# A change to a kernel

A Trainium2 kernel in raw Bass. Each change is traced through the code before it is run; then its result is given, and at the end why.

## The inputs

From the reference program:

~~~python
kernel_name = 'mk_seq_postln_d1_jaxref_r8_30e129'
~~~

The reference program's inputs, by name, type and shape:

~~~text
L0_attn_x: float32 [16, 512, 128]
L0_attn_w_qkv: float32 [128, 384]
L0_attn_b_qkv: float32 [384]
L0_attn_w_proj: float32 [128, 128]
L0_attn_b_proj: float32 [128]
L0_ffn_attn_nw: float32 [128]
L0_ffn_attn_nb: float32 [128]
L0_ffn_wg: float32 [128, 8]
L0_ffn_inter_w: float32 [8, 128, 512]
L0_ffn_inter_b: float32 [8, 512]
L0_ffn_output_w: float32 [8, 512, 128]
L0_ffn_output_b: float32 [8, 128]
L0_ffn_res_inter_w: float32 [128, 512]
L0_ffn_res_inter_b: float32 [512]
L0_ffn_res_output_w: float32 [512, 128]
L0_ffn_res_output_b: float32 [128]
L0_ffn_res_coef: float32 [128, 2]
~~~

## The kernel

This version passes the check below. Parts that the changes do not touch are left out, as marked.

~~~python
from contextlib import ExitStack
import concourse.bass as bass
from concourse import mybir
F32 = mybir.dt.float32
F32R = mybir.dt.float32r
BF16 = mybir.dt.bfloat16
U32 = mybir.dt.uint32
ALU = mybir.AluOpType
ACT = mybir.ActivationFunctionType
AX = mybir.AxisListType
# ... lines 11 to 17 stand in the diff
    IC = I // P
    S = NB * T
    CAP = max(4, -(-S // E))
# ... lines 21 to 28 stand in the diff
            .then_inc(steps, 1)
        ve.tensor_tensor(mom[:, :, 2], stats[:, :, 1], stats[:, :, 4], ALU.subtract).then_inc(steps, 1)
# ... lines 31 to 33 left out
        ve.scalar_tensor_tensor(var[:], mom[:, :, 1], 1.0 / D, var[:], ALU.mult, ALU.add).then_inc(steps, 1)
    with ExitStack() as ctx:
        def sb(name, shape, dt=F32):
            return ctx.enter_context(nc.sbuf_tensor(name, shape, dt))
        def sem(name):
            return ctx.enter_context(nc.semaphore(name))
        res_loaded = sem("res_loaded")
        vecs = sb("vecs", [P, 4 + NG + IC + E * IC + E])
        at = 4 + NG
        b_q, b_v, ln_w, ln_b = (vecs[:, n:n + 1] for n in range(4))
        gc_w = vecs[:, 4:at]
# ... lines 45 to 56 left out
        expo = sb("expo", [P, 3 * J])
        aH = sb("aH", [P, D], F32R)
        aL = sb("aL", [P, D], F32R)
        c_z = sb("c_z", [P, 1])
# ... lines 61 to 85 stand in the diff
        wiL_ready = sem("wiL_ready")
        woL_ready = sem("woL_ready")
        sT_done = sem("sT_done")
        NT = E * TPE
        slots_t = slots_dram.rearrange("(t p j) d -> p t (j d)", p=P, j=J)
        inter_v = inter_w.rearrange("e d i -> d e i")
        output_v = output_w.rearrange("e (c p) d -> p e c d", p=P)
        e_out = sb("e_out", [P, 2, J, D])
        e_stored = [sem(f"e_stored{i}") for i in range(2)]
        xH = sb("xH", [P, 2, T], F32R)
        xL = sb("xL", [P, 2, T], F32R)
        h2 = sb("h2", [P, 2, IC, T])
        r_early = sb("r_early", [P, 2, T])
        xH_ready = sem("xH_ready")
        xL_ready = sem("xL_ready")
        in2_done = sem("in2_done")
        h2_ready = sem("h2_ready")
        out2_done = sem("out2_done")
        r_kept = sem("r_kept")
        y1_ready = sem("y1_ready")
        def wait(eng, s, n):
            if not isinstance(n, int) or n > 0:
                eng.wait_ge(s, n)
        EARLY = 2
# ... lines 110 to 121 stand in the diff
            wait(pe, h2_ready, IC * (b - 1) + c + 1)
            q = slice(c * P, (c + 1) * P)
            pe.matmul(psum[c][:], resH[:, q], xH[:, u], start=True, stop=False)
            pe.matmul(psum[c][:], resL[:, q], xH[:, u], start=False, stop=False)
            pe.matmul(psum[c][:], resH[:, q], xL[:, u], start=False, stop=True).then_inc(in2_done, 1)
# ... lines 127 to 131 left out
        def res_down(pe, b, u, k, j):
# ... lines 133 to 137 left out
            R = psum[4 + k][:, j * D:(j + 1) * D]
            for c in range(IC):
                if j == 0:
                    pe.wait_ge(h2_ready, IC * b + c + 1)
                mm = pe.matmul(R, h2[:, u, c, j * P:(j + 1) * P], res_out[:, c], start=False,
                               stop=(c == IC - 1), skip_group_check=True)
            if j == J - 1:
                mm.then_inc(out2_done, 1)
        def res_keep(act, b):
            act.wait_ge(out2_done, b + 1)
            act.activation(r_early[:, b], psum[4 + b][:], ACT.Copy).then_inc(r_kept, 1)
        def load_weights(sp, e, w):
            wait(sp, wiL_ready, e - 1)
            sp.dma_start(wi_in[:, w], inter_v[:, bass.ds(e, 1)]).then_inc(wi_loaded[w], 16)
            wait(sp, woL_ready, e - 1)
# ... lines 153 to 167 stand in the diff
                return c1.enter_context(nc.sbuf_tensor(name, shape, dt))
            def sem1(name):
                return c1.enter_context(nc.semaphore(name))
# ... lines 171 to 190 left out
            r1 = sb1("r1", [P, 2, J, D])
# ... lines 192 to 196 left out
            nb = sb1("nb", [P, 2, J])
# ... lines 198 to 206 left out
            cg = sb1("cg", [P, 2, J])
            lsel = sb1("lsel", [P, J, E])
# ... lines 209 to 215 stand in the diff
            prep_mm = sem1("prep_mm")
            prep_w = sem1("prep_w")
# ... lines 218 to 241 left out
            nb_ready = sem1("nb_ready")
            s_ready = sem1("s_ready")
# ... lines 244 to 250 stand in the diff
            gex_ready = sem1("gex_ready")
            rank_done = sem1("rank_done")
# ... lines 253 to 257 left out
            def real(b):
                return not isinstance(b, int) or 0 <= b < NB
            def schedule(eng, step):
                for i in range(NB + LAST):
                    step(i, i % 2)
            with nc.Block() as block:
                @block.sync
                def _(sp):
                    def load_xt(b, u):
                        wait(sp, xtL_ready, b - 1)
                        sp.dma_start(xt_in[:, u], x_T[:, bass.ds(b * T, T)]).then_inc(xt_loaded[u], 16)
                    def load_x(b, u):
                        wait(sp, xb_ready, b - 1)
                        wait(sp, pv_done, b - 1)
# ... lines 272 to 274 left out
                    sp.dma_start(w_raw[:].rearrange("p n d -> p (n d)"), w_attn).then_inc(w_loaded, 16)
                    load_xt(0, 0)
                    load_xt(1, 1)
                    load_x(0, 0)
# ... lines 279 to 306 stand in the diff
                    load_tile(sp, 1, 1)
                @block.tensor
                def _(pe):
# ... lines 310 to 326 left out
                    def values(b, u, blocks):
# ... lines 328 to 331 left out
                        for k in blocks:
                            mm = pe.matmul(psum[6][:], x_in[:, u, k], probT[:, u, k], start=(k == 0), stop=(k == J - 1))
                        if blocks[-1] == J - 1:
                            mm.then_inc(pv_done, 1)
                    def rank(b, u):
                        pe.wait_ge(mask_ready, b + 1)
                        pe.wait_ge(gate_step, GS * b + 1)
                        R = psum[7][:, 0:J * E].rearrange("p (j e) -> p j e", j=J)
# ... lines 340 to 344 left out
                        for k in range(J - 1):
                            mm = pe.matmul(R[:, k + 1:J], ident_b[:],
                                           maskb[:, u, k:k + 1, :].broadcast_to([P, J - 1 - k, E]),
                                           start=False, stop=(k == J - 2), skip_group_check=True)
                        mm.then_inc(rank_done, 1)
# ... lines 350 to 355 left out
                    def turn_xn(b, u):
# ... lines 357 to 363 stand in the diff
                            pe.wait_ge(prob_ready, J * b + j + 1)
                            wait(pe, probT_ready, J * b + j - 1)
                            for k in range(J):
                                mm = pe.transpose(psum[4 + j % 2][:, k * P:(k + 1) * P],
                                                  prob[:, j, k * P:(k + 1) * P], ident)
                            mm.then_inc(t_done, 1)
                    def out_proj(b, u):
                        pe.wait_ge(oT_ready, b + 1)
                        for j in range(J):
                            mm = pe.matmul(psum[6][:, j * D:(j + 1) * D], oT[:, j * P:(j + 1) * P], w_vp[:],
                                           start=True, stop=True)
                        mm.then_inc(proj_done, 1)
# ... lines 376 to 382 stand in the diff
                    project(0, 0)
                    pe.wait_ge(prep, 10)
                    pe.wait_ge(consts_loaded, 16)
                    def step(i, u):
# ... lines 387 to 426 left out
                @block.scalar
                def _(act):
# ... lines 429 to 434 stand in the diff
                        wait(act, scores_done, J * (b - 1))
                        act.activation(xtH[:, u], xt_in[:, u], ACT.Copy).then_inc(xtH_ready, 1)
                    def z_high(b, u):
                        act.wait_ge(z_done, b + 1)
                        wait(act, scores_done, J * (b - 1))
                        act.activation(zH[:, u], psum[0][:], ACT.Identity, bias=c_z[:]).then_inc(zH_ready, 1)
                    def exps(b, u):
                        for j in range(J):
# ... lines 443 to 446 left out
                            act.activation(prob[:, j], psum[j][:], ACT.Exp, bias=nmax[:, u, j:j + 1],
# ... lines 448 to 458 stand in the diff
                        wait(act, gate_step, GS * (b - 1))
                        act.activation(gex[:, u], lgd[:], ACT.Exp).then_inc(gex_ready, 1)
                    def o_copy(b, u):
                        act.wait_ge(pv_done, b + 1)
                        wait(act, proj_done, b)
# ... lines 464 to 471 stand in the diff
                        act.activation(probT[:, u, :, j * P:(j + 1) * P],
                                       psum[4 + j % 2][:].rearrange("p (k q) -> p k q", k=J), ACT.Copy)\
# ... lines 474 to 478 left out
                    def step(i, u):
                        v = 1 - u
                        if real(i):
                            exps(i, u)
                        if isinstance(i, int) and i == NB + 1:
                            normalise(i - 2, u)
                        if real(i - 3):
                            gate_exp(i - 3, v)
                        if real(i - 2) and not (isinstance(i, int) and i == NB + 1):
                            normalise(i - 2, u)
                        if real(i + 2):
                            x_high(i + 2, u)
                        if real(i - 1):
                            o_copy(i - 1, v)
                        if real(i + 1):
                            z_high(i + 1, v)
                        if real(i - 2):
                            xnT_copy(i - 2, u)
                        if real(i):
# ... lines 498 to 504 stand in the diff
                                res_gelu(act, 0, 0, c)
                        if isinstance(i, int) and i == NB + 1:
                            res_keep(act, 0)
                    schedule(act, step)
# ... lines 509 to 512 left out
                def _(ve):
# ... lines 514 to 516 left out
                    scale = float(D) ** -0.5
                    ve.tensor_scalar(a_f[:], psum[0][:, 0:D], scale, None, ALU.mult).then_inc(prep, 1)
# ... lines 519 to 521 left out
                    ve.tensor_tensor(aL[:], a_f[:], aH[:].bitcast(F32), ALU.subtract).then_inc(prep, 1)
                    ve.wait_ge(prep_mm, 4)
                    ve.tensor_scalar(c_z[:], psum[1][:, 0:1], scale, None, ALU.mult).then_inc(prep, 1)
# ... lines 525 to 527 left out
                    ve.tensor_copy(ident_b[:], ident).then_inc(prep, 1)
# ... lines 529 to 532 left out
                    def z_low(b, u):
                        ve.wait_ge(zH_ready, b + 1)
                        wait(ve, scores_done, J * (b - 1))
                        ve.scalar_tensor_tensor(zL[:, u], psum[0][:], c_z[:], zH[:, u].bitcast(F32),
                                                ALU.add, ALU.subtract).then_inc(zL_ready, 1)
# ... lines 538 to 547 left out
                    def slots_and_coefs(b, u):
                        s0, g0 = SS * b, GS * b
                        R = psum[7][:, 0:J * E].rearrange("p (j e) -> p j e", j=J)
# ... lines 551 to 554 left out
                        ve.tensor_reduce(gsum[:, 0], gex[:, u, :, 0:E], AX.X, ALU.add).then_inc(gate_step, 1)
                        ve.wait_ge(slot_step, s0 + 1)
                        ve.tensor_reduce(loc[:], lsel[:], AX.X, ALU.add).then_inc(slot_step, 1)
                        ve.tensor_reduce(gsum[:, 1], gex[:, u, :, E:NG], AX.X, ALU.add).then_inc(gate_step, 1)
# ... lines 559 to 564 left out
                        ve.scalar_tensor_tensor(slo[:, 1], loc[:], float(CAP), slo[:, 0], ALU.is_lt, ALU.mult)\
                            .then_inc(slot_step, 1)
                        ve.wait_ge(gate_step, g0 + 10)
# ... lines 568 to 576 stand in the diff
                        ve.wait_ge(gate_step, GS * (b + 1))
                        ve.scalar_tensor_tensor(coefs(b, 2), loc[:], float(CAP), cg[:, u], ALU.is_lt, ALU.mult)\
# ... lines 579 to 583 left out
                    def x_norm(b, u):
# ... lines 585 to 588 left out
                        for j in range(J):
                            ve.scalar_tensor_tensor(r1[:, u, j], psum[6][:, j * D:(j + 1) * D], rinv[:, j:j + 1],
                                                    xb[:, u, j], ALU.mult, ALU.add).then_inc(r1_ready, 1)
                        wait(ve, mom_step, MS * b)
                        for j in range(J):
                            ve.wait_ge(r1_ready, J * b + j + 1)
                            ve.bn_stats(stats[:, j], r1[:, u, j]).then_inc(stats_ready, 1)
# ... lines 596 to 646 left out
                    ve.tensor_tensor(bias_lo[:], bias_raw[:], bias_hi[:].bitcast(F32), ALU.subtract).then_inc(prep_w, 1)
# ... lines 648 to 650 left out
                    ve.scalar_tensor_tensor(bias_sum[:], bias_hi[:].bitcast(F32), cst[0:2, 0:1], bias_lo[:],
                                            ALU.mult, ALU.add).then_inc(prep_w, 1)
                    ve.wait_ge(prep_w, 7)
                    ve.wait_ge(zero_set, 1)
                    ve.tensor_copy(bias_pair[:].rearrange("p j d -> p (j d)"), zero_t[:]).then_inc(prep_w, 1)
                    ve.tensor_copy(ones_pair[:], zero_t[:, 0:P]).then_inc(prep_w, 1)
                    ve.wait_ge(prep_w, 9)
                    ve.tensor_copy(bias_pair[0:2], bias_sum[:].rearrange("p (a d) -> p a d", a=1)
                                   .broadcast_to([2, J, D])).then_inc(prep_w, 1)
                    ve.tensor_copy(ones_pair[0:2], ones_row[:]).then_inc(prep_w, 1)
                    def step(i, u):
                        v = 1 - u
                        if real(i):
                            row_max(i, u, 0)
                            row_max(i, u, 1)
                        if real(i - 2):
                            norm_bias(i - 2, u)
                        if real(i):
                            row_max(i, u, 2)
                            row_max(i, u, 3)
                        if real(i - 3):
                            gate(i - 3, v)
                            slots_and_coefs(i - 3, v)
                        if real(i - 1):
                            row_sums(i - 1, v)
                        if real(i + 1):
                            z_low(i + 1, v)
                        if real(i - 3):
                            slot_coef(i - 3, v)
# ... lines 680 to 686 stand in the diff
                    ve.wait_ge(gate_step, GS * NB)
# ... lines 688 to 693 stand in the diff
                    po.wait_ge(w_loaded, 16 * W_DMAS)
                    po.tensor_copy(bv_b[:], b_v.broadcast_to([P, P])).then_inc(prep_g, 1)
                    po.wait_ge(prep_g, 4)
                    def x_low(b, u):
                        po.wait_ge(xtH_ready, b + 1)
                        wait(po, scores_done, J * (b - 1))
                        po.tensor_tensor(xtL[:, u], xt_in[:, u], xtH[:, u].bitcast(F32), ALU.subtract)\
                            .then_inc(xtL_ready, 1)
                    def x_bias(b, u):
                        po.wait_ge(x_loaded[u], (b // 2 + 1) * 16)
                        wait(po, r1_ready, J * (b - 1))
                        po.tensor_tensor(xb[:, u], x_in[:, u],
                                         b_vp[:].rearrange("p (a d) -> p a d", a=1).broadcast_to([P, J, D]),
                                         ALU.add).then_inc(xb_ready, 1)
                    def factors(b, u):
                        po.wait_ge(vq_ready, 2 * b + 2)
                        wait(po, xn_ready, J * (b - 1))
                        po.tensor_tensor(rs[:, u, 0], vq[:, u, 0], expo[:, 0:J], ALU.pow).then_inc(rs_ready, 1)
                        wait(po, s_ready, b - 1)
# ... lines 713 to 715 left out
                        po.wait_ge(rs_ready, 2 * b + 2)
                        po.tensor_tensor(coef_all[:, bass.ds(b, 1), :, 3], rs[:, u, 1], rs[:, u, 2], ALU.mult)\
# ... lines 718 to 723 stand in the diff
                        if real(i - 2):
                            factors(i - 2, u)
                        if real(i):
                            x_bias(i, u)
                        if real(i + 2):
# ... lines 729 to 739 stand in the diff
            def sem2(name):
                return c2.enter_context(nc.semaphore(name))
            wiH = sb2("wiH", [P, 2, I], F32R)
            wiL = sb2("wiL", [P, 2, I], F32R)
# ... lines 744 to 761 left out
            down_done = sem2("down_done")
# ... lines 763 to 769 stand in the diff
                return not isinstance(e, int) or e < E
            def schedule(eng, step):
                for t in range(NT + 2):
                    step(t, t // 2, t % 4)
# ... lines 774 to 790 stand in the diff
                    def turn(t, k):
# ... lines 792 to 798 stand in the diff
                        if c == 0:
# ... lines 800 to 816 left out
                    def back(t):
                        pe.wait_ge(eT_ready, t + 1)
                        wait(pe, e_ready, t)
                        for j in range(J):
                            mm = pe.transpose(psum[5][:, j * P:(j + 1) * P], eT[:, j * P:(j + 1) * P], ident)
                        mm.then_inc(back_done, 1)
                    turn(0, 0)
                    def step(t, e, k):
                        if real(t + 1):
                            turn(t + 1, (k + 1) % 4)
                        for c in range(IC):
                            if real(t):
                                up(t, e, k, c)
                            if isinstance(t, int) and t == NT:
                                pe.wait_ge(h_ready, IC * (NT - 1) + c + 1)
                                res_up(pe, EARLY, EARLY % 2, c)
                            if real(t - 1):
                                down(t - 1, e if k % 2 else e - 1, (k - 1) % 4, c)
                            if c == 1 and real(t - 2):
                                back(t - 2)
                    schedule(pe, step)
                @block.scalar
                def _(act):
                    def s_norm(t, u):
                        act.wait_ge(sT_done, t + 1)
                        wait(act, sL_ready, t)
                        act.activation(s_f[:], psum[6][:], ACT.Identity, bias=ln_b, scale=ln_w).then_inc(sT_ready, 1)
                    def gelu(t, e, k, c):
                        act.wait_ge(in_done, IC * t + c + 1)
                        wait(act, hL_ready, IC * (t - 1) + c + 1)
                        act.activation(h[:, c], psum[c][:], ACT.Gelu_apprx_tanh,
                                       bias=e_bcol[:, e, c:c + 1]).then_inc(h_ready, 1)
                    def e_bias(t):
                        act.wait_ge(down_done, IC * (t + 1))
                        wait(act, back_done, t)
# ... lines 852 to 858 stand in the diff
                        act.wait_ge(wi_loaded[w], (e // 2 + 1) * 16)
                        wait(act, in_done, IC * TPE * (e - 1))
                        act.activation(wiH[:, w], wi_in[:, w], ACT.Copy).then_inc(wiH_ready, 1)
                    def out_high(e, w):
                        act.wait_ge(wo_loaded[w], (e // 2 + 1) * 16)
                        wait(act, down_done, IC * TPE * (e - 1))
                        act.activation(woH[:, w], wo_in[:, w], ACT.Copy).then_inc(woH_ready, 1)
# ... lines 866 to 868 left out
                    def step(t, e, k):
                        if real(t + 1):
                            s_norm(t + 1, 1 - k % 2)
                        if isinstance(t, int) and t == NT - 1:
                            res_high(act, EARLY, EARLY % 2)
                        if real(t):
                            gelu(t, e, k, 0)
                            if k % 2 == 0 and more(e + 1):
                                in_high(e + 1, 1 - k // 2)
                            if k % 2 == 1 and more(e + 1):
                                out_high(e + 1, 1 - k // 2)
                            gelu(t, e, k, 1)
                        if isinstance(t, int) and t == NT:
                            for c in range(2):
                                res_gelu(act, EARLY, EARLY % 2, c)
                        if real(t - 2):
                            e_copy(t - 2, k % 2)
                        if real(t):
                            gelu(t, e, k, 2)
                            gelu(t, e, k, 3)
                        if isinstance(t, int) and t == NT:
                            res_high(act, EARLY + 1, (EARLY + 1) % 2)
                            for c in range(2, IC):
                                res_gelu(act, EARLY, EARLY % 2, c)
# ... lines 893 to 898 stand in the diff
                        ve.wait_ge(wiH_ready, e + 1)
                        wait(ve, in_done, IC * TPE * (e - 1))
                        ve.tensor_tensor(wiL[:, w], wi_in[:, w], wiH[:, w].bitcast(F32), ALU.subtract)\
# ... lines 902 to 907 left out
                    def s_split(t, u):
# ... lines 909 to 912 left out
                        ve.tensor_tensor(sL[:, u], s_f[:], sH[:, u].bitcast(F32), ALU.subtract).then_inc(sL_ready, 1)
# ... lines 914 to 923 left out
                    def step(t, e, k):
                        if real(t + 1):
                            s_split(t + 1, 1 - k % 2)
                        if isinstance(t, int) and NT - 1 <= t <= NT:
                            res_low(ve, EARLY + t - (NT - 1), (EARLY + t - (NT - 1)) % 2)
                        if real(t):
                            for c in range(IC):
                                h_split(t, k % 2, c)
                                if c == 1 and k % 2 == 0 and more(e + 1):
                                    prepare(e + 1, 1 - k // 2)
                                if c == 1 and k % 2 == 1 and more(e + 1):
                                    prepare_out(e + 1, 1 - k // 2)
                    schedule(ve, step)
        with ExitStack() as c3:
            def sb3(name, shape, dt=F32):
                return c3.enter_context(nc.sbuf_tensor(name, shape, dt))
            def sem3(name):
                return c3.enter_context(nc.semaphore(name))
            moe = sb3("moe", [P, 4, J, D])
            y0 = sb3("y0", [P, 2, J, D])
            y1 = sb3("y1", [P, J, D])
            y2 = sb3("y2", [P, 2, J, D])
# ... lines 946 to 948 left out
            var2 = sb3("var2", [P, J])
# ... lines 950 to 956 stand in the diff
            mom2_step = sem3("mom2_step")
            mean2_ready = sem3("mean2_ready")
            ve2_ready = sem3("ve2_ready")
# ... lines 960 to 965 stand in the diff
            def late(b, first=EARLY):
                return not isinstance(b, int) or first <= b < NB
            def schedule(eng, step):
                for b in range(EARLY, NB + 3):
                    step(b, b % 2, b % 4)
            with nc.Block() as block:
                @block.tensor
                def _(pe):
                    def step(b, u, k):
                        for c in range(IC):
                            if late(b, EARLY + 1):
                                res_up(pe, b, u, c)
                            if late(b - 1):
                                res_down(pe, b - 1, 1 - u, (k - 1) % 4, c)
                    schedule(pe, step)
# ... lines 981 to 987 stand in the diff
                                .then_inc(y0_ready, 1)
                    def step(b, u, k):
                        if real(b - 2) and not (isinstance(b, int) and (b <= EARLY + 2 or b == NB)):
                            weigh(b - 2, u, (k - 2) % 4)
                        for c in range(IC):
                            if late(b, EARLY + 1):
                                res_gelu(act, b, u, c)
                            if c == 1 and isinstance(b, int) and b == EARLY + 2:
                                weigh(1, 1, 1)
                            if c == 1 and isinstance(b, int) and b == NB - 1:
                                weigh(NB - 2, 1 - u, (k - 1) % 4)
                        if late(b + 2):
                            res_high(act, b + 2, u)
                        if isinstance(b, int) and b == EARLY + 1:
                            weigh(0, 0, 0)
                        if isinstance(b, int) and b == EARLY + 2:
                            weigh(2, 0, 2)
# ... lines 1005 to 1029 stand in the diff
                    def total(b, u, k):
                        if isinstance(b, int) and b < EARLY:
# ... lines 1032 to 1035 left out
                        ve.wait_ge(y0_ready, J * (b + 1))
                        wait(ve, y2_ready, J * b)
                        for j in range(J):
                            ve.scalar_tensor_tensor(y1[:, j], r[:, j * D:(j + 1) * D], coef_all[:, b, j, 0:1],
                                                    y0[:, u, j], ALU.mult, ALU.add).then_inc(y1_ready, 1)
# ... lines 1041 to 1047 stand in the diff
                        for j in range(J):
                            ve.wait_ge(y2_ready, J * b + j + 1)
                            ve.bn_stats(st2[:, j], y2[:, u, j]).then_inc(st2_ready, 1)
# ... lines 1051 to 1055 left out
                        ve.tensor_scalar(ve2[:, u], var2[:], LN_EPS, None, ALU.add).then_inc(ve2_ready, 1)
                    def norm(b, u):
# ... lines 1058 to 1060 left out
                        for j in range(J):
                            ve.tensor_scalar(res[:, u, j], y2[:, u, j], mean2[:, u, j:j + 1], rs2[:, u, j:j + 1],
                                             ALU.subtract, ALU.mult).then_inc(res_ready, 1)
                    def step(b, u, k):
                        first = isinstance(b, int) and b <= EARLY + 2
                        if isinstance(b, int) and b == NB:
                            norm(b - 3, 1 - u)
                        if late(b + 2) and first:
                            res_low(ve, b + 2, u)
                        if real(b - 2):
                            total(b - 2, u, (k - 2) % 4)
                        if late(b + 2) and not first:
                            res_low(ve, b + 2, u)
                        if real(b - 3) and not (isinstance(b, int) and b == NB):
                            norm(b - 3, 1 - u)
# ... lines 1076 to 1082 stand in the diff
                                .then_inc(stored[1 - u], 16)
                    schedule(sp, step)
                    for k in range(2):
                        sp.wait_ge(stored[k], 16 * NB // 2)
_OUT = (16, 512, 128)
def kernel(**inputs):
# ... lines 1089 to 1093 left out
    NB, T, D = x.shape
    P_, J = 128, T // 128
    E, _, I = a["ffn_inter_w"].shape
    w = a["attn_w_qkv"]
    c = np.ascontiguousarray
    consts = np.zeros((P_, 2 * P_ + J * E), np.float32)
# ... lines 1100 to 1105 stand in the diff
        "w_attn": c(np.concatenate([w[:, :D].T, w[:, D:2 * D].T, w[:, 2 * D:].T, a["attn_w_proj"]], axis=1)),
        "b_proj": c(a["attn_b_proj"]),
        "small": c(np.concatenate([
            a["attn_b_qkv"][:D, None], a["attn_b_qkv"][2 * D:, None], a["ffn_attn_nw"][:, None],
            a["ffn_attn_nb"][:, None], a["ffn_wg"], a["ffn_res_coef"], a["ffn_res_inter_b"].reshape(I // P_, P_).T,
            a["ffn_inter_b"].reshape(E * (I // P_), P_).T,
            a["ffn_output_b"].T], axis=1)),
# ... lines 1113 to 1119 stand in the diff
            for n, v in arrays.items()}
    out = nc.dram_tensor("out", _OUT, F32, kind="ExternalOutput").ap()
    build(nc, *args.values(), out)
    r = run_bass_kernel_spmd(nc, [arrays], core_ids=[0])
    return r.results[0]["out"]
~~~

## The check

Each version is built for the chip and then run in the instruction-level simulator with its race detector on. The run must end, and the outputs must be finite and agree with the reference within bounds. A version can fail by a data race, a semaphore race, a deadlock, NaN or inf, wrong values, a read of memory that it has not written, or a refusal by the build. The simulator fills memory that was never written with NaN and refuses most reads of bytes that still belong to an earlier tile.

## Change 1, to the kernel above

~~~diff
--- before.py
+++ after.py
@@ -11,7 +11,8 @@
 P = 128
 LN_EPS = 1e-5
 GATE_LN_EPS = 1e-12
-def build(nc, x_tok, x_T, w_attn, b_proj, small, inter_w, output_w, res_w, res_out_w, res_out_b, consts, out):
+def build(nc, x_tok, x_T, w_attn, b_proj, small, inter_w, output_w, res_w, res_out_w, res_out_b, consts, tokens,
+          out):
     NB, T, D = x_tok.shape
     J = T // P
     E, _, I = inter_w.shape
@@ -21,8 +22,10 @@
     TPE = CAP // T
     NG = E + 2
     assert D == P and J == 4 and TPE == 2 and NB % 2 == 0
-    slots_dram = nc.dram_tensor("slots_dram", [S, D], F32).ap()
-    moe_dram = nc.dram_tensor("moe_dram", [S + 1, D], F32).ap()
+    RW = D + 4
+    RING = 6
+    slots_dram = nc.dram_tensor("slots_dram", [S, RW], F32).ap()
+    moe_dram = nc.dram_tensor("moe_dram", [S, D], F32).ap()
     MS = 4
     def moments(ve, stats, mom, var, steps, done):
         ve.tensor_reduce(mom[:, :, 0:2], stats[:].rearrange("p j (h f) -> p j f h", h=2)[:, :, 1:3], AX.X, ALU.add)\
@@ -61,25 +64,24 @@
         w_vp = sb("w_vp", [P, D])
         b_vp = sb("b_vp", [P, D])
         zero_t = sb("zero_t", [P, I])
+        empty_t = sb("empty_t", [P, J, RW])
+        tok_t = sb("tok_t", [P, NB * J], U32)
         resH = sb("resH", [P, I], F32R)
         resL = sb("resL", [P, I], F32R)
         res_out = sb("res_out", [P, IC, D])
         ident = cst[:, 0:P]
         desc = cst[:, 2 * P:2 * P + J * E].rearrange("p (j e) -> p j e", j=J)
-        kept = sb("kept", [P, NB, 2, T])
+        rows = sb("rows", [P, NB, J, RW])
+        kept_T = sb("kept_T", [P, NB, T])
         slot_all = sb("slot_all", [P, NB, J], U32)
         coef_all = sb("coef_all", [P, NB, J, 4])
         psum = [ctx.enter_context(nc.psum_tensor(f"bank{i}", [P, 512], F32)) for i in range(8)]
-        xn_both = sb("xn_both", [P, 2, 2, T])
-        xn = xn_both[:, :, 0].rearrange("p u (j d) -> p u j d", j=J)
-        xnT = xn_both[:, :, 1]
-        slot_i = sb("slot_i", [P, 2, J], U32)
         slot_ready = sem("slot_ready")
-        slot_kept = sem("slot_kept")
         scattered = [sem(f"scattered{i}") for i in range(2)]
+        moe_zeroed = sem("moe_zeroed")
         wi_in = sb("wi_in", [P, 2, I])
         wo_in = sb("wo_in", [P, 2, IC, D])
-        s_in = sb("s_in", [P, 2, J, D])
+        s_in = sb("s_in", [P, RING, J, RW])
         wi_loaded = [sem(f"wi_loaded{i}") for i in range(2)]
         wo_loaded = [sem(f"wo_loaded{i}") for i in range(2)]
         s_loaded = [sem(f"s_loaded{i}") for i in range(2)]
@@ -110,12 +112,11 @@
         assert NB > 4 + EARLY and NB % 4 == 0
         def res_high(act, b, u):
             wait(act, in2_done, IC * (b - 1))
-            act.activation(xH[:, u:u + 1], kept[:, bass.ds(b, 1), 1], ACT.Copy).then_inc(xH_ready, 1)
+            act.activation(xH[:, u], kept_T[:, b], ACT.Copy).then_inc(xH_ready, 1)
         def res_low(ve, b, u):
             ve.wait_ge(xH_ready, b + 1)
             wait(ve, in2_done, IC * (b - 1))
-            ve.tensor_tensor(xL[:, u:u + 1], kept[:, bass.ds(b, 1), 1], xH[:, u:u + 1].bitcast(F32),
-                             ALU.subtract).then_inc(xL_ready, 1)
+            ve.tensor_tensor(xL[:, u], kept_T[:, b], xH[:, u].bitcast(F32), ALU.subtract).then_inc(xL_ready, 1)
         def res_up(pe, b, u, c):
             if c == 0:
                 pe.wait_ge(xL_ready, b + 1)
@@ -153,15 +154,14 @@
             sp.dma_start(wo_in[:, w:w + 1], output_v[:, bass.ds(e, 1)]).then_inc(wo_loaded[w], 16)
         def load_tile(sp, t, u):
             wait(sp, sT_done, t - 1)
-            sp.dma_start(s_in[:, u].rearrange("p j d -> p (j d)"), slots_t[:, bass.ds(t, 1)])\
-                .then_inc(s_loaded[u], 16)
+            wait(sp, e_stored[u], 16 * J * ((t - RING) // 2 + 1))
+            sp.dma_start(s_in[:, t % RING].rearrange("p j d -> p (j d)"), slots_t[:, t]).then_inc(s_loaded[u], 16)
         def scatter(po, b, u):
             po.wait_ge(slot_ready, b + 1)
-            po.tensor_copy(slot_all[:, bass.ds(b, 1)], slot_i[:, u:u + 1]).then_inc(slot_kept, 1)
             for j in range(J):
                 po.indirect_dma_start(out=slots_dram,
-                                      out_offset=bass.IndirectOffsetOnAxis(ap=slot_i[:, u, j:j + 1], axis=0),
-                                      in_=xn[:, u, j], in_offset=None, bounds_check=S - 1,
+                                      out_offset=bass.IndirectOffsetOnAxis(ap=slot_all[:, b, j:j + 1], axis=0),
+                                      in_=rows[:, b, j], in_offset=None, bounds_check=S - 1,
                                       oob_is_err=False).then_inc(scattered[u], 16)
         with ExitStack() as c1:
             def sb1(name, shape, dt=F32):
@@ -209,7 +209,10 @@
             loc = sb1("loc", [P, J])
             slo = sb1("slo", [P, 2, J])
             w_loaded = sem1("w_loaded")
-            zeroed = sem1("zeroed")
+            emptied = sem1("emptied")
+            empty_set = sem1("empty_set")
+            tok_loaded = sem1("tok_loaded")
+            tok_set = sem1("tok_set")
             zero_set = sem1("zero_set")
             prep = sem1("prep")
             prep_g = sem1("prep_g")
@@ -244,7 +247,6 @@
             xn_ready = sem1("xn_ready")
             xnT_done = sem1("xnT_done")
             xnT_ready = sem1("xnT_ready")
-            xn_kept = [sem(f"xn_kept{i}") for i in range(2)]
             logit_done = sem1("logit_done")
             gate_step = sem1("gate_step")
             mask_ready = sem1("mask_ready")
@@ -279,28 +281,25 @@
                     sp.dma_start(res_raw[:], res_w).then_inc(res_w_loaded, 16)
                     sp.dma_start(bias_raw[:], res_out_b).then_inc(res_w_loaded, 16)
                     load_xt(2, 0)
-                    slots_z = slots_dram.rearrange("(q p m r) d -> q p m (r d)", q=4, p=P, r=I // D)
+                    slots_z = slots_dram.rearrange("(q p m r) d -> q p m (r d)", q=4, p=P, r=J)
+                    moe_z = moe_dram.rearrange("(q p m r) d -> q p m (r d)", q=4, p=P, r=J)
                     def step(i, u):
                         v = 1 - u
                         if real(i + 3):
                             load_xt(i + 3, v)
                         if real(i + 1):
                             load_x(i + 1, v)
-                        if real(i - 2):
-                            sp.wait_ge(xnT_ready, i - 1)
-                            sp.dma_start(kept[:, bass.ds(i - 2, 1)], xn_both[:, u]).then_inc(xn_kept[u], 16)
-                        if isinstance(i, int) and i < 2:
-                            sp.wait_ge(zero_set, 1)
+                        if i < 2:
+                            sp.wait_ge(empty_set, 3)
                             for q in (2 * i, 2 * i + 1):
-                                sp.dma_start(slots_z[q], zero_t[:].rearrange("p (a n) -> p a n", a=1)
-                                             .broadcast_to([P, S // (4 * P * (I // D)), I])).then_inc(zeroed, 16)
-                            if i == 1:
-                                sp.dma_start(moe_dram[S:S + 1, :], zero_t[0:1, 0:D]).then_inc(zeroed, 16)
+                                sp.dma_start(slots_z[q], empty_t[:].rearrange("p (a j) d -> p a (j d)", a=1)
+                                             .broadcast_to([P, S // (4 * P * J), J * RW])).then_inc(emptied, 16)
+                        if 4 <= i < 8:
+                            sp.dma_start(moe_z[i - 4], zero_t[:].rearrange("p (a n) -> p a n", a=1)
+                                         .broadcast_to([P, S // (4 * P * J), J * D])).then_inc(moe_zeroed, 16)
                     schedule(sp, step)
                     load_weights(sp, 0, 0)
                     load_weights(sp, 1, 1)
-                    for k in range(2):
-                        sp.wait_ge(xn_kept[k], 16 * NB // 2)
                     for k in range(2):
                         sp.wait_ge(scattered[k], 16 * J * NB // 2)
                     load_tile(sp, 0, 0)
@@ -357,7 +356,7 @@
                         pe.wait_ge(xn_ready, J * (b + 1))
                         wait(pe, slot_step, SS * (b - 1) + 1)
                         for j in range(J):
-                            mm = pe.transpose(psum[7][:, j * P:(j + 1) * P], xn[:, u, j], ident)
+                            mm = pe.transpose(psum[7][:, j * P:(j + 1) * P], rows[:, b, j, 0:D], ident)
                         mm.then_inc(xnT_done, 1)
                     def turn_probs(b, u, blocks):
                         for j in blocks:
@@ -376,7 +375,7 @@
                     def logits(b, u):
                         pe.wait_ge(xnT_ready, b + 1)
                         for j in range(J):
-                            mm = pe.matmul(psum[7][:, j * NG:(j + 1) * NG], xnT[:, u, j * P:(j + 1) * P], gc_w[:],
+                            mm = pe.matmul(psum[7][:, j * NG:(j + 1) * NG], kept_T[:, b, j * P:(j + 1) * P], gc_w[:],
                                            start=True, stop=True)
                         mm.then_inc(logit_done, 1)
                     pe.wait_ge(prep, 5)
@@ -429,6 +428,7 @@
                     act.dma_start(vecs[:], small).then_inc(w_loaded, 16)
                     act.dma_start(bproj_row[:], b_proj.rearrange("(a d) -> a d", a=1)).then_inc(w_loaded, 16)
                     act.dma_start(cst[:], consts).then_inc(consts_loaded, 16)
+                    act.dma_start(tok_t[:], tokens).then_inc(tok_loaded, 16)
                     act.dma_start(res_out[:], res_out_w.rearrange("(c p) d -> p c d", p=P)).then_inc(res_loaded, 16)
                     def x_high(b, u):
                         act.wait_ge(xt_loaded[u], (b // 2 + 1) * 16)
@@ -448,11 +448,8 @@
                                            accum_out=rsum[:, u, j:j + 1]).then_inc(prob_ready, 1)
                     def normalise(b, u):
                         act.wait_ge(nb_ready, b + 1)
-                        wait(act, xnT_done, b - 1)
-                        wait(act, xn_kept[u], (b // 2) * 16)
-                        wait(act, scattered[u], (b // 2) * 16 * J)
-                        for j in range(J):
-                            act.activation(xn[:, u, j], r1[:, u, j], ACT.Identity, bias=nb[:, u, j:j + 1],
+                        for j in range(J):
+                            act.activation(rows[:, b, j, 0:D], r1[:, u, j], ACT.Identity, bias=nb[:, u, j:j + 1],
                                            scale=rs[:, u, 0, j:j + 1]).then_inc(xn_ready, 1)
                     def gate_exp(b, u):
                         act.wait_ge(gate_step, GS * b + 4)
@@ -464,8 +461,7 @@
                         act.activation(oT[:], psum[6][:], ACT.Copy).then_inc(oT_ready, 1)
                     def xnT_copy(b, u):
                         act.wait_ge(xnT_done, b + 1)
-                        wait(act, logit_done, b - 1)
-                        act.activation(xnT[:, u], psum[7][:], ACT.Identity, bias=ln_b, scale=ln_w).then_inc(xnT_ready, 1)
+                        act.activation(kept_T[:, b], psum[7][:], ACT.Identity, bias=ln_b, scale=ln_w).then_inc(xnT_ready, 1)
                     def probT_copy(b, u, j):
                         act.wait_ge(t_done, J * b + j + 1)
                         wait(act, pv_done, b - 1)
@@ -498,7 +494,7 @@
                             for j in range(J):
                                 probT_copy(i, u, j)
                         if isinstance(i, int) and NB - 1 <= i < NB - 1 + EARLY:
-                            act.wait_ge(xn_kept[i - (NB - 1)], 16)
+                            act.wait_ge(xnT_ready, i - (NB - 1) + 1)
                             res_high(act, i - (NB - 1), i - (NB - 1))
                         if isinstance(i, int) and i == NB:
                             for c in range(IC):
@@ -568,9 +564,7 @@
                         ve.tensor_tensor(coef_all[:, bass.ds(b, 1), :, 0:2], gex[:, u, :, E:NG], spread(grec[:, 1], 2),
                                          ALU.mult).then_inc(gate_step, 1)
                         ve.wait_ge(slot_step, s0 + 4)
-                        wait(ve, scattered[u], (b // 2) * 16 * J)
-                        wait(ve, slot_kept, b - 1)
-                        ve.tensor_scalar(slot_i[:, u], slo[:, 1], float(S), None, ALU.add).then_inc(slot_ready, 1)
+                        ve.tensor_scalar(slot_all[:, b], slo[:, 1], float(S), None, ALU.add).then_inc(slot_ready, 1)
                         ve.wait_ge(gate_step, g0 + 11)
                         ve.tensor_tensor(cg[:, u], coefs(b, 1), grec[:, 0], ALU.mult).then_inc(gate_step, 1)
                     def slot_coef(b, u):
@@ -680,7 +674,7 @@
                         if real(i - 1):
                             x_norm(i - 1, v)
                         if isinstance(i, int) and NB - 1 <= i < NB - 1 + EARLY:
-                            ve.wait_ge(xn_kept[i - (NB - 1)], 16)
+                            ve.wait_ge(xnT_ready, i - (NB - 1) + 1)
                             res_low(ve, i - (NB - 1), i - (NB - 1))
                     schedule(ve, step)
                     ve.wait_ge(slot_step, SS * NB)
@@ -688,6 +682,9 @@
                 @block.gpsimd
                 def _(po):
                     po.memset(zero_t[:], 0.0).then_inc(zero_set, 1)
+                    po.memset(empty_t[:], 0.0).then_inc(empty_set, 1)
+                    po.wait_ge(empty_set, 1)
+                    po.memset(empty_t[:, :, D:D + 1].bitcast(U32), S).then_inc(empty_set, 2)
                     po.memset(expo[:, 0:J], -0.5).then_inc(prep_g, 1)
                     po.memset(expo[:, J:2 * J], 0.5).then_inc(prep_g, 1)
                     po.memset(expo[:, 2 * J:3 * J], -0.5).then_inc(prep_g, 1)
@@ -718,6 +715,9 @@
                             .then_inc(s_ready, 1)
                     x_low(0, 0)
                     x_low(1, 1)
+                    po.wait_ge(tok_loaded, 16)
+                    po.tensor_copy(rows[:, :, :, D].rearrange("p b j -> p (b j)").bitcast(U32), tok_t[:])\
+                        .then_inc(tok_set, 1)
                     po.wait_ge(prep, 8)
                     def step(i, u):
                         v = 1 - u
@@ -729,11 +729,11 @@
                             x_low(i + 2, u)
                         if real(i - 3):
                             if isinstance(i, int) and i == 3:
-                                po.wait_ge(zeroed, 80)
+                                po.wait_ge(emptied, 64)
+                                po.wait_ge(tok_set, 1)
                             scatter(po, i - 3, v)
                     schedule(po, step)
                     po.wait_ge(s_ready, NB)
-                    po.wait_ge(slot_kept, NB)
         with ExitStack() as c2:
             def sb2(name, shape, dt=F32):
                 return c2.enter_context(nc.sbuf_tensor(name, shape, dt))
@@ -763,7 +763,6 @@
             eT_ready = sem2("eT_ready")
             back_done = sem2("back_done")
             e_ready = sem2("e_ready")
-            moe_t = moe_dram[0:S, :].rearrange("(t p j) d -> p t (j d)", p=P, j=J)
             def real(t):
                 return not isinstance(t, int) or 0 <= t < NT
             def more(e):
@@ -774,17 +773,11 @@
             with nc.Block() as block:
                 @block.sync
                 def _(sp):
-                    def store(t, u):
-                        sp.wait_ge(e_ready, t + 1)
-                        sp.dma_start(moe_t[:, bass.ds(t, 1)], e_out[:, u].rearrange("p j d -> p (j d)"))\
-                            .then_inc(e_stored[u], 16)
                     def step(t, e, k):
                         if real(t + 2):
                             load_tile(sp, t + 2, k % 2)
                         if k % 2 == 1 and more(e + 2):
                             load_weights(sp, e + 2, k // 2)
-                        if real(t - 2):
-                            store(t - 2, k % 2)
                     schedule(sp, step)
                 @block.tensor
                 def _(pe):
@@ -792,7 +785,7 @@
                         pe.wait_ge(s_loaded[k % 2], (t // 2 + 1) * 16)
                         wait(pe, sT_ready, t)
                         for j in range(J):
-                            mm = pe.transpose(psum[6][:, j * P:(j + 1) * P], s_in[:, k % 2, j], ident)
+                            mm = pe.transpose(psum[6][:, j * P:(j + 1) * P], s_in[:, t % RING, j, 0:D], ident)
                         mm.then_inc(sT_done, 1)
                     def up(t, e, k, c):
                         w = k // 2
@@ -852,7 +845,7 @@
                         act.activation(eT[:], psum[4][:], ACT.Identity, bias=e_obcol[:, t // TPE:t // TPE + 1]).then_inc(eT_ready, 1)
                     def e_copy(t, u):
                         act.wait_ge(back_done, t + 1)
-                        wait(act, e_stored[u], (t // 2) * 16)
+                        wait(act, e_stored[u], (t // 2) * 16 * J)
                         act.activation(e_out[:, u].rearrange("p j d -> p (j d)"), psum[5][:], ACT.Copy)\
                             .then_inc(e_ready, 1)
                     def in_high(e, w):
@@ -893,6 +886,22 @@
                         if real(t - 1):
                             e_bias(t - 1)
                     schedule(act, step)
+                @block.gpsimd
+                def _(po):
+                    def give_back(t, u):
+                        po.wait_ge(e_ready, t + 1)
+                        for j in range(J):
+                            po.indirect_dma_start(
+                                out=moe_dram,
+                                out_offset=bass.IndirectOffsetOnAxis(
+                                    ap=s_in[:, t % RING, j, D:D + 1].bitcast(U32), axis=0),
+                                in_=e_out[:, u, j], in_offset=None, bounds_check=S - 1,
+                                oob_is_err=False).then_inc(e_stored[u], 16)
+                    po.wait_ge(moe_zeroed, 64)
+                    def step(t, e, k):
+                        if real(t - 2):
+                            give_back(t - 2, k % 2)
+                    schedule(po, step)
                 @block.vector
                 def _(ve):
                     def prepare(e, w):
@@ -950,7 +959,7 @@
             ve2 = sb3("ve2", [P, 2, J])
             rs2 = sb3("rs2", [P, 2, J])
             res = sb3("res", [P, 2, J, D])
-            gathered = [sem3(f"gathered{i}") for i in range(4)]
+            moe_loaded = [sem3(f"moe_loaded{i}") for i in range(4)]
             y0_ready = sem3("y0_ready")
             y2_ready = sem3("y2_ready")
             st2_ready = sem3("st2_ready")
@@ -960,6 +969,7 @@
             rs2_ready = sem3("rs2_ready")
             res_ready = sem3("res_ready")
             stored = [sem3(f"stored{i}") for i in range(2)]
+            moe_v = moe_dram.rearrange("(b p j) d -> p b (j d)", p=P, j=J)
             out_v = out.rearrange("b (p j) d -> p b (j d)", j=J)
             def real(b):
                 return not isinstance(b, int) or 0 <= b < NB
@@ -981,7 +991,7 @@
                 @block.scalar
                 def _(act):
                     def weigh(b, u, k):
-                        act.wait_ge(gathered[k], (b // 4 + 1) * 16 * J)
+                        act.wait_ge(moe_loaded[k], (b // 4 + 1) * 16)
                         wait(act, y1_ready, J * (b - 1))
                         for j in range(J):
                             act.activation(y0[:, u, j], moe[:, k, j], ACT.Copy, scale=coef_all[:, b, j, 2:3])\
@@ -1005,25 +1015,13 @@
                     schedule(act, step)
                 @block.gpsimd
                 def _(po):
-                    def gather(b, k):
-                        for j in range(J):
-                            po.indirect_dma_start(out=moe[:, k, j], out_offset=None, in_=moe_dram,
-                                                  in_offset=bass.IndirectOffsetOnAxis(ap=slot_all[:, b, j:j + 1], axis=0),
-                                                  bounds_check=S, oob_is_err=False).then_inc(gathered[k], 16)
                     def factor(b, u):
                         po.wait_ge(ve2_ready, b + 1)
                         wait(po, res_ready, J * (b - 1))
                         po.tensor_tensor(rs2[:, u], ve2[:, u], expo[:, 0:J], ALU.pow).then_inc(rs2_ready, 1)
-                    for k in range(2):
-                        po.wait_ge(e_stored[k], 16 * NT // 2)
-                    for b in range(EARLY + 1):
-                        gather(b, b)
                     def step(b, u, k):
                         if real(b - 3):
                             factor(b - 3, 1 - u)
-                        if real(b + 1):
-                            wait(po, y0_ready, J * (b - 2))
-                            gather(b + 1, (k + 1) % 4)
                     schedule(po, step)
                 @block.vector
                 def _(ve):
@@ -1041,7 +1039,7 @@
                         wait(ve, res_ready, J * (b - 1))
                         for j in range(J):
                             ve.wait_ge(y1_ready, J * b + j + 1)
-                            ve.scalar_tensor_tensor(y2[:, u, j], kept[:, bass.ds(b, 1), 0, j * D:(j + 1) * D],
+                            ve.scalar_tensor_tensor(y2[:, u, j], rows[:, b, j, 0:D],
                                                     coef_all[:, b, j, 3:4], y1[:, j],
                                                     ALU.mult, ALU.add).then_inc(y2_ready, 1)
                         wait(ve, mean2_ready, b)
@@ -1076,7 +1074,17 @@
                     schedule(ve, step)
                 @block.sync
                 def _(sp):
+                    def load_moe(b):
+                        wait(sp, y0_ready, J * (b - 3))
+                        sp.dma_start(moe[:, b % 4].rearrange("p j d -> p (j d)"), moe_v[:, b])\
+                            .then_inc(moe_loaded[b % 4], 16)
+                    for k in range(2):
+                        sp.wait_ge(e_stored[k], 16 * J * NT // 2)
+                    for b in range(4):
+                        load_moe(b)
                     def step(b, u, k):
+                        if 4 <= b + 2 < NB:
+                            load_moe(b + 2)
                         if real(b - 3):
                             sp.wait_ge(res_ready, J * (b - 2))
                             sp.dma_start(out_v[:, bass.ds(b - 3, 1)], res[:, 1 - u].rearrange("p j d -> p (j d)"))\
@@ -1100,6 +1108,7 @@
     consts[:, :P_] = np.eye(P_)
     consts[:, P_:2 * P_] = np.triu(np.ones((P_, P_)), 1)
     consts[:, 2 * P_:] = np.tile(E - np.arange(E), J)
+    tokens = np.arange(NB * T, dtype=np.uint32).reshape(NB, P_, J).transpose(1, 0, 2).reshape(P_, NB * J)
     arrays = {
         "x_tok": c(x),
         "x_T": c(x.reshape(NB, P_, J, D).transpose(3, 0, 2, 1).reshape(D, NB * T)),
@@ -1113,7 +1122,7 @@
         "inter_w": c(a["ffn_inter_w"]), "output_w": c(a["ffn_output_w"]),
         "res_w": c(a["ffn_res_inter_w"]), "res_out_w": c(a["ffn_res_output_w"]),
         "res_out_b": c(np.tile(a["ffn_res_output_b"], (2, 1))),
-        "consts": consts,
+        "consts": consts, "tokens": c(tokens),
     }
     nc = bacc.Bacc("TRN2", target_bir_lowering=False, num_devices=1)
     args = {n: nc.dram_tensor(n, v.shape, mybir.dt.from_np(v.dtype), kind="ExternalInput").ap()
~~~

### Trace

1. Hunks in order.
   - Signature: `tokens` added.
   - DRAM: `slots_dram` becomes `[S, RW]` with RW = 132; `moe_dram` becomes `[S, D]`.
   - SBUF: `empty_t`, `tok_t`, `rows`, `kept_T` added; `kept`, `xn_both`, `slot_i` removed; `s_in` has RING = 6 slots. `moe_zeroed` added, `slot_kept` removed.
   - `res_high`/`res_low` read `kept_T[:, b]`. `load_tile` gains an `e_stored` wait. `scatter` sends `rows[:, b, j]` by `slot_all`.
   - Phase 1 semaphores: `emptied`, `empty_set`, `tok_loaded`, `tok_set` in; `zeroed`, `xn_kept` out.
   - Sync fills both DRAM tensors; the store of `kept` goes.
   - Tensor: `turn_xn` and `logits` move to the new buffers.
   - Scalar: loads `tok_t`; `normalise` and `xnT_copy` lose waits.
   - Vector: `slot_all[:, b]` is written directly, two waits gone; EARLY waits use `xnT_ready`.
   - GpSimd: two `empty_t` memsets, token copy into column D, `emptied` 64.
   - Phase 2: the store becomes `give_back` on gpsimd. Phase 3: gathers become `load_moe` on sync. Host: `tokens`.

2. Shapes and space. NB = 16, T = 512, D = 128, J = 4, S = 8192, NT = 16. The broadcast of `zero_t` to J·D = 512 columns fits I = 512, since `slots_z` formerly used r = I // D for the same four rows (IC = 4 columns of P). m = 8192/(4·128·4) = 4, so each of four fills covers 2048 rows. Persistent bytes per partition: out 65536 + 8192 + 32 + 4096 = 77856; in 33792 + 32768 + 2112 + 256 + 12672 = 81600. Growth is 3744 bytes; the total needs left-out allocations and cannot be formed.

3. Token numbering. The host gives token (b, p, j) the value 512b + 4p + j in column 4b + j. `moe_v` reads `"(b p j) d -> p b (j d)"`, the same number. Values are below 8192, exact even through an fp32 copy. The numbering agrees.

4. Empty and dropped rows. The column D memset gives empty slots index 8192; with `bounds_check=S - 1` = 8191 `give_back` skips them. A dropped token has slot S and is skipped by the first scatter; its `moe_dram` row keeps the zero from `moe_z`. Are the fills ordered? Sync sends `emptied` at i = 0, 1 (4 × 16 = 64), waited before `scatter(0)`; `moe_zeroed` is 64 from i = 4..7, waited by gpsimd before any `give_back`. Both close.

5. `empty_set`. First memset +1, `po.wait_ge(empty_set, 1)`, second memset +2, sync waits for 3. The sum is 3, so the wait is met only after both. The Trainium skill lists compute semaphores as incremented by 1; whether an amount of 2 is refused is not settled by that line. Some risk remains, small.

6. Who writes `rows`? All its uses are new, so none can be in left-out lines. Writers: `normalise` writes `rows[:, b, j, 0:D]`, columns 0..127. The token copy writes `rows[:, :, :, D]`, column 128. No line writes columns 129..131. Readers: `turn_xn` takes 0:D, phase 3 takes 0:D, but `scatter` has `in_=rows[:, b, j]`, all 132 columns. For b = 0, j = 0 this reads 12 bytes per partition that nothing wrote. The memset of `empty_t` covers all 132 columns of its own tensor, yet that goes to `slots_dram`, not to `rows`. Could the order matter? No: on every schedule, for every b and j, those three words are unwritten, so they hold the simulator's NaN.

7. Does the NaN reach arithmetic? `load_tile` carries 132 columns to `s_in`, but the transpose reads `0:D` and `give_back` reads only column D. The output values would stay untouched. The fault is thus the read itself: the DMA source covers never-written bytes, which the check names as a failure.

8. Removed waits in phase 1. `xn`, `xnT` and `slot_i` had two slots; `rows`, `kept_T` and `slot_all` have one per b, so their WAR waits have no target left. Scatters of b and b + 2 may now share `scattered[u]` in flight, but the only wait is for the full 16·4·8 = 512, which needs every one. `res_low(0)` waits for `xnT_ready` 1 and `xH_ready`; `logits` waits for `xnT_ready` b + 1. Ordered.

9. The s_in ring. For t = 2..5, (t − 6)//2 + 1 is −1, −1, 0, 0, hence no wait. For t = 6 the wait is 64 on `e_stored[0]`: tile 0 fully scattered. For t = 15 it is 16·4·5 = 320 on `e_stored[1]`: tiles 1, 3, 5, 7, 9. Could tile t + 2 fill the count early? `e_copy(t + 2)` first waits for all prior scatters of its parity, and `give_back(t + 2)` needs its `e_ready`. Partial counts cannot mix. Index bytes are safe until then, and `e_out` too.

10. Deadlock in phase 2. Sync at step t loads t + 2, needing the scatter of t − 4; `e_copy(t − 4)` is in scalar step t − 2 and does not need tile t + 2. No cycle.

11. Phase 3. Sync waits for 16·4·16/2 = 512 on each `e_stored`. Load 4 (step 2) waits for `y0_ready` 4, tile 0 weighed; load 15 (step 13) waits for 48, tile 11 weighed. `moe_loaded[k]` at (b // 4 + 1)·16 belongs to one load at a time. At step 3, load 5 waits for `weigh(1)` at scalar step 4, which needs no store from sync. At middle steps `weigh(b − 2)` depends on stores of earlier steps only. Runs through.

12. Forecast. Step 6 is certain on every schedule: the first `scatter` reads columns 129..131 of `rows`, never written. The increment of 2 is only a possible refusal. Since those NaN words enter no arithmetic, a checker that let DMAs copy them would let the version pass. The likelier result is a stop at the unwritten read.

Verdict before the run: it reads memory that it has not written, or goes out of bounds (chance of passing: 30 in 100).

### Result

The version read memory that it had not written, or went out of bounds.

~~~text
RuntimeError: Attempt to read data for sbuf tensor rows (id: 28) accessed memory that's partially uninitialized
~~~

## Trying a fix

Step 6 found this fault: the tensor `rows` in the message is partially uninitialized in columns 129..131, which `in_=rows[:, b, j]` reads. A repair can write those columns for every b and j and order that write before `scatter(0)`; narrowing the transfer would change the row layout.

~~~diff
--- before.py
+++ after.py
@@ -716,4 +716,5 @@
                     x_low(0, 0)
                     x_low(1, 1)
+                    po.memset(rows[:, :, :, D + 1:RW], 0.0).then_inc(tok_set, 1)
                     po.wait_ge(tok_loaded, 16)
                     po.tensor_copy(rows[:, :, :, D].rearrange("p b j -> p (b j)").bitcast(U32), tok_t[:])\
@@ -731,5 +732,5 @@
                             if isinstance(i, int) and i == 3:
                                 po.wait_ge(emptied, 64)
-                                po.wait_ge(tok_set, 1)
+                                po.wait_ge(tok_set, 2)
                             scatter(po, i - 3, v)
                     schedule(po, step)
~~~

The memset fills columns 129..131, the token copy column 128 and `normalise` columns 0..127, so all 132 are written and no two writers overlap. `tok_set` reaches 2 only after both Pool writes, before any scatter. No SBUF is added. The remaining risks are a second fault hidden behind this read, such as the indirect transfers in phase 2, or a race reported in the ring. Chance of passing: 82 in 100.

The patched version passed the check.

The run confirms that `rows` was the unwritten source and that the patched version runs to its end; it was not run on a chip. The patch removes the read of unwritten bytes at the cost of one more Pool memset, and each row transferred still carries three unused words. Since nothing uses those words, the patch satisfies the check and changes no output value. "narrowing the transfer would change the row layout" is not shown: shortening `in_` alone leaves `slots_dram` at `[S, RW]`, and no run tried it.

## Why change 1 failed

The check states the deciding rule: a version fails by a read of memory that it has not written. The message shows that a DMA source counts as a read, although by the code no arithmetic uses these bytes. Before the change `scatter` sent `xn[:, u, j]`, D columns wide, and `normalise` filled all of them. By the code a chip would compute the same outputs with or without the padding written (not run).

The trace in hindsight. The forecast was right, by the right cause. Step 6 decided it, by setting the writers of `rows` column by column against the source of `scatter`. Step 7 holds too: the words enter no arithmetic.

The result settles the doubt in step 12: the simulator refuses a DMA that merely copies unwritten bytes. The doubt in step 5 over `then_inc(empty_set, 2)` is settled for the build and the simulator, since the patched version keeps that increment and passes. So is the space total, which step 2 left open because allocations were not printed: the patch adds no buffer, and the build accepts the kernel.

To carry over. When rows are padded with extra columns and a DMA moves the whole row, list the writers column by column up to the padded width. Padding that no computation uses must still be written before the simulator lets a DMA read it.
